# Attention prologue reworked: start order of loads and weight copies, opening PSUM jobs spread among the first max tiles, and the ones fills split between two semaphores

A Trainium2 kernel in raw Bass, reviewed for correctness before it was run.

## The reference

~~~python
import numpy as np
import jax
import jax.numpy as jnp
def _softmax(x, axis=-1):
    return jax.nn.softmax(x, axis=axis)
def _gelu(x):
    return jax.nn.gelu(x, approximate=True)
def _silu(x):
    return jax.nn.silu(x)
def _sigmoid(x):
    return jax.nn.sigmoid(x)
def _layernorm(x, axis=-1, eps=1e-05):
    m = jnp.mean(x, axis=axis, keepdims=True)
    v = jnp.var(x, axis=axis, keepdims=True)
    return (x - m) / jnp.sqrt(v + eps)
def _scatter_add(tgt, idx, src, axis=0):
    return tgt.at[idx].add(src)
def _segment_sum(src, seg, n):
    return jax.ops.segment_sum(src, seg, n)
kernel_name = 'mk_macaron_d1_jaxref_r4_82be6f'
def setup_inputs(seed: int=0):
    np.random.seed(seed)
    _w = jnp.asarray
    def _L0_attn_setup():
        import jax, jax.numpy as jnp
        import numpy as np
        from math import sqrt
        EMBED = 256
        HEADS = 16
        key = jax.random.key(seed)
        k1, k2, k3, k4, k5 = jax.random.split(key, 5)
        x = jax.random.normal(k1, (2, 512, EMBED), dtype=jnp.float32)
        s = 1.0 / sqrt(EMBED)
        W_qkv = jax.random.normal(k2, (EMBED, 3 * EMBED), dtype=jnp.float32) * s
        b_qkv = jax.random.normal(k3, (3 * EMBED,), dtype=jnp.float32) * 0.01
        W_out = jax.random.normal(k4, (EMBED, EMBED), dtype=jnp.float32) * s
        b_out = jax.random.normal(k5, (EMBED,), dtype=jnp.float32) * 0.01
        return {'x': x, 'W_qkv': W_qkv, 'b_qkv': b_qkv, 'W_out': W_out, 'b_out': b_out}
    _L0_attn_in = _L0_attn_setup()
    def _L0_ffn_setup():
        import jax, jax.numpy as jnp
        import numpy as np
        B, T, D = (8, 1024, 256)
        NUM_SLOTS = 64
        TOP_K = 8
        DQ = D // 4
        DH = D // 2
        def _forward(x, slot_init, w1, b1, w2, b2, tau, Wih, Whh, bih, bhh, wq, bq, wk, bk, wv, bv, ln_g, ln_b, wvp, bvp, wo, bo):
            Bx, Tx, Dx = x.shape
            S = jnp.broadcast_to(slot_init[None], (Bx, NUM_SLOTS, Dx)).astype(x.dtype)
            slot_mean = jnp.broadcast_to(S.mean(axis=1, keepdims=True), (Bx, Tx, Dx))
            ctx = jnp.concatenate([x, slot_mean], axis=-1)
            h = jax.nn.gelu(ctx @ w1 + b1, approximate=False)
            route_logits = (h @ w2 + b2) / (jnp.abs(tau) + 0.1)
            topk_vals, topk_idx = jax.lax.top_k(route_logits, TOP_K)
            topk_w = jax.nn.softmax(topk_vals, axis=-1)
            alpha = (jax.nn.one_hot(topk_idx, NUM_SLOTS, dtype=x.dtype) * topk_w[..., None]).sum(axis=-2)
            slot_input = jnp.einsum('bts,btd->bsd', alpha, x)
            denom = alpha.sum(axis=1) + 1e-08
            si = slot_input / denom[..., None]
            gi = si @ Wih.T + bih
            gh = S @ Whh.T + bhh
            i_r, i_z, i_n = jnp.split(gi, 3, axis=-1)
            h_r, h_z, h_n = jnp.split(gh, 3, axis=-1)
            r = jax.nn.sigmoid(i_r + h_r)
            z = jax.nn.sigmoid(i_z + h_z)
            n = jnp.tanh(i_n + r * h_n)
            S_new = (1.0 - z) * n + z * S
            q = S_new @ wq + bq
            k = S_new @ wk + bk
            v = S_new @ wv + bv
            scale = DQ ** (-0.5)
            attn = jax.nn.softmax(jnp.einsum('bsq,btq->bst', q, k) * scale, axis=-1)
            S_comm = jnp.einsum('bst,btd->bsd', attn, v)
            y = S_new + S_comm
            mu = y.mean(axis=-1, keepdims=True)
            var = y.var(axis=-1, keepdims=True)
            y = (y - mu) * jax.lax.rsqrt(var + 1e-05) * ln_g + ln_b
            slot_values = y @ wvp + bvp
            out = jnp.einsum('bts,bsd->btd', alpha, slot_values)
            return out @ wo + bo
        key = jax.random.key(seed)
        ks = jax.random.split(key, 24)
        n = lambda k, shp, s=0.02: jax.random.normal(k, shp, dtype=jnp.float32) * s
        return {'x': jax.random.normal(ks[0], (B, T, D), dtype=jnp.float32), 'slot_init': n(ks[1], (NUM_SLOTS, D)), 'w1': n(ks[2], (2 * D, DH)), 'b1': jnp.zeros((DH,)), 'w2': n(ks[3], (DH, NUM_SLOTS)), 'b2': jnp.zeros((NUM_SLOTS,)), 'tau': jnp.ones((1,)), 'Wih': n(ks[4], (3 * D, D)), 'Whh': n(ks[5], (3 * D, D)), 'bih': jnp.zeros((3 * D,)), 'bhh': jnp.zeros((3 * D,)), 'wq': n(ks[6], (D, DQ)), 'bq': jnp.zeros((DQ,)), 'wk': n(ks[7], (D, DQ)), 'bk': jnp.zeros((DQ,)), 'wv': n(ks[8], (D, D)), 'bv': jnp.zeros((D,)), 'ln_g': jnp.ones((D,)), 'ln_b': jnp.zeros((D,)), 'wvp': n(ks[9], (D, D)), 'bvp': jnp.zeros((D,)), 'wo': n(ks[10], (D, D)), 'bo': jnp.zeros((D,))}
    _L0_ffn_in = _L0_ffn_setup()
    _d = {'L0_attn_x': _L0_attn_in['x'], 'L0_attn_W_qkv': _L0_attn_in['W_qkv'], 'L0_attn_b_qkv': _L0_attn_in['b_qkv'], 'L0_attn_W_out': _L0_attn_in['W_out'], 'L0_attn_b_out': _L0_attn_in['b_out'], 'L0_ffn_slot_init': _L0_ffn_in['slot_init'], 'L0_ffn_w1': _L0_ffn_in['w1'], 'L0_ffn_b1': _L0_ffn_in['b1'], 'L0_ffn_w2': _L0_ffn_in['w2'], 'L0_ffn_b2': _L0_ffn_in['b2'], 'L0_ffn_tau': _L0_ffn_in['tau'], 'L0_ffn_Wih': _L0_ffn_in['Wih'], 'L0_ffn_Whh': _L0_ffn_in['Whh'], 'L0_ffn_bih': _L0_ffn_in['bih'], 'L0_ffn_bhh': _L0_ffn_in['bhh'], 'L0_ffn_wq': _L0_ffn_in['wq'], 'L0_ffn_bq': _L0_ffn_in['bq'], 'L0_ffn_wk': _L0_ffn_in['wk'], 'L0_ffn_bk': _L0_ffn_in['bk'], 'L0_ffn_wv': _L0_ffn_in['wv'], 'L0_ffn_bv': _L0_ffn_in['bv'], 'L0_ffn_ln_g': _L0_ffn_in['ln_g'], 'L0_ffn_ln_b': _L0_ffn_in['ln_b'], 'L0_ffn_wvp': _L0_ffn_in['wvp'], 'L0_ffn_bvp': _L0_ffn_in['bvp'], 'L0_ffn_wo': _L0_ffn_in['wo'], 'L0_ffn_bo': _L0_ffn_in['bo']}
    _x0 = _d['L0_attn_x']
    _d['L0_attn_x'] = jax.random.normal(jax.random.fold_in(jax.random.key(seed), 1), (16, 1024, 256), dtype=_x0.dtype)
    del _x0
    return _d
def reference(L0_attn_x, L0_attn_W_qkv, L0_attn_b_qkv, L0_attn_W_out, L0_attn_b_out, L0_ffn_slot_init, L0_ffn_w1, L0_ffn_b1, L0_ffn_w2, L0_ffn_b2, L0_ffn_tau, L0_ffn_Wih, L0_ffn_Whh, L0_ffn_bih, L0_ffn_bhh, L0_ffn_wq, L0_ffn_bq, L0_ffn_wk, L0_ffn_bk, L0_ffn_wv, L0_ffn_bv, L0_ffn_ln_g, L0_ffn_ln_b, L0_ffn_wvp, L0_ffn_bvp, L0_ffn_wo, L0_ffn_bo):
    def _L0_attn_ref(x, W_qkv, b_qkv, W_out, b_out):
        import jax, jax.numpy as jnp
        import numpy as np
        from math import sqrt
        EMBED = 256
        HEADS = 16
        B, N, E = x.shape
        H = HEADS
        d = E // H
        qkv = x @ W_qkv + b_qkv
        q, k, v = jnp.split(qkv, 3, axis=2)
        q = q.reshape(B, N, H, d)
        k = k.reshape(B, N, H, d)
        v = v.reshape(B, N, H, d)
        energy = jnp.einsum('bqhe,bkhe->bqhk', q, k)
        attn = jax.nn.softmax(energy, axis=-1) / sqrt(E)
        out = jnp.einsum('bihv,bvhd->bihd', attn, v)
        out = out.reshape(B, N, E)
        return out @ W_out + b_out
    def _L0_ffn_ref(x, slot_init, w1, b1, w2, b2, tau, Wih, Whh, bih, bhh, wq, bq, wk, bk, wv, bv, ln_g, ln_b, wvp, bvp, wo, bo):
        import jax, jax.numpy as jnp
        import numpy as np
        B, T, D = (8, 1024, 256)
        NUM_SLOTS = 64
        TOP_K = 8
        DQ = D // 4
        DH = D // 2
        def _forward(x, slot_init, w1, b1, w2, b2, tau, Wih, Whh, bih, bhh, wq, bq, wk, bk, wv, bv, ln_g, ln_b, wvp, bvp, wo, bo):
            Bx, Tx, Dx = x.shape
            S = jnp.broadcast_to(slot_init[None], (Bx, NUM_SLOTS, Dx)).astype(x.dtype)
            slot_mean = jnp.broadcast_to(S.mean(axis=1, keepdims=True), (Bx, Tx, Dx))
            ctx = jnp.concatenate([x, slot_mean], axis=-1)
            h = jax.nn.gelu(ctx @ w1 + b1, approximate=False)
            route_logits = (h @ w2 + b2) / (jnp.abs(tau) + 0.1)
            topk_vals, topk_idx = jax.lax.top_k(route_logits, TOP_K)
            topk_w = jax.nn.softmax(topk_vals, axis=-1)
            alpha = (jax.nn.one_hot(topk_idx, NUM_SLOTS, dtype=x.dtype) * topk_w[..., None]).sum(axis=-2)
            slot_input = jnp.einsum('bts,btd->bsd', alpha, x)
            denom = alpha.sum(axis=1) + 1e-08
            si = slot_input / denom[..., None]
            gi = si @ Wih.T + bih
            gh = S @ Whh.T + bhh
            i_r, i_z, i_n = jnp.split(gi, 3, axis=-1)
            h_r, h_z, h_n = jnp.split(gh, 3, axis=-1)
            r = jax.nn.sigmoid(i_r + h_r)
            z = jax.nn.sigmoid(i_z + h_z)
            n = jnp.tanh(i_n + r * h_n)
            S_new = (1.0 - z) * n + z * S
            q = S_new @ wq + bq
            k = S_new @ wk + bk
            v = S_new @ wv + bv
            scale = DQ ** (-0.5)
            attn = jax.nn.softmax(jnp.einsum('bsq,btq->bst', q, k) * scale, axis=-1)
            S_comm = jnp.einsum('bst,btd->bsd', attn, v)
            y = S_new + S_comm
            mu = y.mean(axis=-1, keepdims=True)
            var = y.var(axis=-1, keepdims=True)
            y = (y - mu) * jax.lax.rsqrt(var + 1e-05) * ln_g + ln_b
            slot_values = y @ wvp + bvp
            out = jnp.einsum('bts,bsd->btd', alpha, slot_values)
            return out @ wo + bo
        return _forward(x, slot_init, w1, b1, w2, b2, tau, Wih, Whh, bih, bhh, wq, bq, wk, bk, wv, bv, ln_g, ln_b, wvp, bvp, wo, bo)
    x = L0_attn_x
    x = x + 0.5 * _L0_ffn_ref(_layernorm(x, axis=-1), L0_ffn_slot_init, L0_ffn_w1, L0_ffn_b1, L0_ffn_w2, L0_ffn_b2, L0_ffn_tau, L0_ffn_Wih, L0_ffn_Whh, L0_ffn_bih, L0_ffn_bhh, L0_ffn_wq, L0_ffn_bq, L0_ffn_wk, L0_ffn_bk, L0_ffn_wv, L0_ffn_bv, L0_ffn_ln_g, L0_ffn_ln_b, L0_ffn_wvp, L0_ffn_bvp, L0_ffn_wo, L0_ffn_bo)
    x = x + _L0_attn_ref(_layernorm(x, axis=-1), L0_attn_W_qkv, L0_attn_b_qkv, L0_attn_W_out, L0_attn_b_out)
    x = x + 0.5 * _L0_ffn_ref(_layernorm(x, axis=-1), L0_ffn_slot_init, L0_ffn_w1, L0_ffn_b1, L0_ffn_w2, L0_ffn_b2, L0_ffn_tau, L0_ffn_Wih, L0_ffn_Whh, L0_ffn_bih, L0_ffn_bhh, L0_ffn_wq, L0_ffn_bq, L0_ffn_wk, L0_ffn_bk, L0_ffn_wv, L0_ffn_bv, L0_ffn_ln_g, L0_ffn_ln_b, L0_ffn_wvp, L0_ffn_bvp, L0_ffn_wo, L0_ffn_bo)
    return x
_drawn_inputs = setup_inputs
def setup_inputs(seed=0):
    import zlib
    import numpy as np
    out = dict(_drawn_inputs(seed))
    spreads = {'L0_ffn_b1': (0.0, 0.8),
     'L0_ffn_b2': (0.0, 0.8),
     'L0_ffn_bih': (0.0, 0.1),
     'L0_ffn_bhh': (0.0, 0.432),
     'L0_ffn_bq': (0.0, 2.0),
     'L0_ffn_bk': (0.0, 2.0),
     'L0_ffn_bv': (0.0, 0.1),
     'L0_ffn_ln_g': (1.0, 0.6),
     'L0_ffn_ln_b': (0.0, 0.8),
     'L0_ffn_bvp': (0.0, 0.1),
     'L0_ffn_bo': (0.0, 0.1)}
    factors = {'L0_attn_b_qkv': 55.081,
     'L0_attn_b_out': 5.844,
     'L0_ffn_slot_init': 8.0,
     'L0_ffn_w1': 8.0,
     'L0_ffn_w2': 8.0,
     'L0_ffn_Wih': 7.372,
     'L0_ffn_Whh': 8.0,
     'L0_ffn_wq': 35.914,
     'L0_ffn_wk': 8.0,
     'L0_ffn_wv': 3.586}
    for name, (base, spread) in spreads.items():
        noise = np.random.default_rng([zlib.crc32(name.encode()), seed]).standard_normal(out[name].shape)
        drawn = base * np.exp(spread * noise) if base else spread * noise
        out[name] = jnp.asarray(drawn.astype(out[name].dtype))
    for name, factor in factors.items():
        out[name] = (out[name] * factor).astype(out[name].dtype)
    return out
~~~

## The kernel before

This version passed the check below.

Parts that the change does not touch are left out, as marked.

~~~python
from contextlib import ExitStack
import concourse.bass as bass
from concourse import mybir
F32 = mybir.dt.float32
BF16 = mybir.dt.bfloat16
ALU = mybir.AluOpType
ACT = mybir.ActivationFunctionType
AX = mybir.AxisListType
P = 128
HALF = 512
EPS = 1e-5
NEG = -3.0e38
class Consts:
    pass
def clear(nc, sems):
    nums = sorted(s.num for s in sems)
    starts = [n for n in nums if n - 1 not in nums]
    with nc.Block() as block:
        @block.sync
        def _(sp):
            for n in starts:
                end = n
# ... lines 23 to 25 left out
def build_setup(nc, ctx, d):
    D, F = d["L0_ffn_w1"].shape[0] // 2, d["L0_ffn_w1"].shape[1]
    S = d["L0_ffn_slot_init"].shape[0]
    G3 = d["L0_ffn_Wih"].shape[0]
    KT, MT = D // P, G3 // P
    c = Consts()
    c.D, c.F, c.S, c.G3, c.KT, c.MT = D, F, S, G3, KT, MT
    def sb(name, shape, dt=F32):
        return ctx.enter_context(nc.sbuf_tensor(name, shape, dt))
# ... lines 35 to 56 left out
    with ExitStack() as own:
        def tmp(name, shape, dt=F32):
            return own.enter_context(nc.sbuf_tensor(name, shape, dt))
        def sem(name):
            return ctx.enter_context(nc.semaphore(name))
# ... lines 62 to 78 left out
        ps = own.enter_context(nc.psum_tensor("ps_setup", [P, 8, HALF], F32))
# ... lines 80 to 93 left out
        def _(sp):
            def load(dst, src):
                sp.dma_start(dst, src).then_inc(loaded, 16)
                n_sync.append(1)
            load(wih[:, :, :], d["L0_ffn_Wih"].rearrange("(m p) d -> p m d", p=P))
# ... lines 99 to 109 left out
        def _(act):
            def load(dst, src):
                act.dma_start(dst, src).then_inc(loaded_act, 16)
                n_act.append(1)
            load(c.wq[:, :, :], d["L0_ffn_wq"].rearrange("(k p) f -> p k f", p=P))
# ... lines 115 to 125 left out
        @block.gpsimd
        def _(pool):
            nc.gpsimd.memset(c.ident[:, :], 0.0).then_inc(filled, 1)
            pool.wait_ge(filled, 1)
            nc.gpsimd.affine_select(out=c.ident[:, :], in_=c.ident[:, :], compare_op=ALU.not_equal, fill=1.0,
                                    base=0, pattern=[[-1, P]], channel_multiplier=1).then_inc(ident_ready, 1)
            nc.gpsimd.memset(c.ones[:, :], 1.0).then_inc(filled, 1)
            nc.gpsimd.memset(c.neg_half[:, :], -0.5).then_inc(filled, 1)
            pool.wait_ge(filled, 3)
        groups = KT * MT * P // HALF
        @block.tensor
# ... lines 137 to 161 left out
        def _(dve):
# ... lines 163 to 180 left out
            src = ps[:, 6, 0:KT * S].rearrange("p (k s) -> p k s", k=KT)
            dve.tensor_copy(c.slots_t[:, :, :], src).then_inc(slots_taken, 1)
            dve.wait_ge(slots_taken, 1)
            dve.tensor_reduce(slot_sum[:, :], c.slots_t[:, :, :], AX.X, ALU.add).then_inc(slots_taken, 1)
# ... lines 185 to 197 left out
def build_ffn(nc, c, tag, x_in, x_out, bo):
    B, T, D = x_in.shape
    S, KT, MT, F = c.S, c.KT, c.MT, c.F
    TT = T // P
    NS = B * S
    PAIRS = B // 2
    R = 4
    def rows(t, b):
        return t[bass.ds(b, 1)].rearrange("a (p t) d -> (a p) t d", t=TT)
    with ExitStack() as ctx:
        def sb(name, shape, dt=F32, on=ctx):
            return on.enter_context(nc.sbuf_tensor(f"{tag}_{name}", shape, dt))
        def sem(name):
            sems.append(ctx.enter_context(nc.semaphore(f"{tag}_{name}")))
# ... lines 212 to 216 left out
        with ExitStack() as own:
# ... lines 218 to 238 left out
            ps_turn = own.enter_context(nc.psum_tensor(f"{tag}_ps_turn", [P, 2, HALF], F32))
            ps_hid = own.enter_context(nc.psum_tensor(f"{tag}_ps_hid", [P, 2, HALF], F32))
            ps_logit = own.enter_context(nc.psum_tensor(f"{tag}_ps_logit", [P, TT, S], F32))
            ps_si = own.enter_context(nc.psum_tensor(f"{tag}_ps_si", [P, HALF], F32))
            ps_at = own.enter_context(nc.psum_tensor(f"{tag}_ps_at", [P, 2, HALF], F32))
# ... lines 244 to 267 left out
            FILLS = KT * T // HALF
            assert FILLS == 4 and TT == 8
            LOW = TT // 2
# ... lines 271 to 281 left out
            def _(sp):
                for r in range(R):
                    sp.dma_start(x_ring[:, r, :, 0:D], rows(x_in, r)).then_inc(x_loaded[r], 16)
                def load(b, q, r, n):
                    if 2 <= n < B - 2:
                        sp.wait_ge(si_ready, b - 1)
                        sp.dma_start(x_ring[:, (r + 2) % R, :, 0:D], rows(x_in, b + 2)).then_inc(x_loaded[(r + 2) % R], 16)
                over_batches(sp, load)
            @block.gpsimd
            def _(pool):
                pool.memset(x_ring[:, :, :, D:D + 1], 1.0).then_inc(ones_set, 1)
                def rsqrt(b):
                    pool.wait_ge(var_ready, b + 1)
                    pool.tensor_tensor(rstd[:, :], var_eps[:, :], c.neg_half[:, 0:TT], ALU.pow).then_inc(rstd_ready, 1)
                rsqrt(0)
                def step(b, q, r, n):
                    if n + 1 < B:
                        pool.wait_ge(xn_high, b + 1)
                        rsqrt(b + 1)
                over_batches(pool, step)
            @block.vector
            def _(dve):
                def statistics(b, r):
                    base = b * (2 * TT)
                    dve.wait_ge(x_loaded[r], b * (16 // R) + (16 - r * (16 // R)))
                    for t in range(TT):
                        dve.bn_stats(stats[:, t, :], x_ring[:, r, t, 0:D]).then_inc(stat_step, 1)
# ... lines 309 to 486 left out
        with ExitStack() as own:
# ... lines 488 to 510 left out
            ps = own.enter_context(nc.psum_tensor(f"{tag}_ps_slot", [P, 8, HALF], F32))
# ... lines 512 to 526 left out
            NH = NS // HALF
# ... lines 528 to 676 left out
            @block.gpsimd
            def _(pool):
                pool.memset(slot_out[:, :, :, :], 0.0).then_inc(out_zero, 1)
                pool.wait_ge(y_var, 1)
                pool.tensor_tensor(rstd[:, :], var_eps[:, :], c.neg_half[:, 0:PAIRS], ALU.pow).then_inc(y_rstd, 1)
            @block.scalar
            def _(act):
# ... lines 684 to 689 left out
                for n, (dst, bias) in enumerate(((q_t, c.bq), (k_t, c.bk))):
                    act.wait_ge(qk_ready, n + 1)
                    act.activation(cols(dst[:, :]), ps[0:S, 4 + 2 * n:6 + 2 * n, :], ACT.Identity,
                                   bias=bias[:, 0:1]).then_inc(qk_taken, 1)
                act.wait_ge(soft_step, 2)
# ... lines 695 to 703 left out
        with ExitStack() as own:
            RP = 4
            xc = sb("xc", [P, RP, 2, TT, D], F32, own)
            ps = own.enter_context(nc.psum_tensor(f"{tag}_ps_back", [P, TT, 2, D], F32))
# ... lines 708 to 716 left out
            def _(sp):
                def step(q, first):
                    for r in range(RP):
                        if not first:
                            sp.wait_ge(stored[r], q * 32)
                        for e in range(2):
                            sp.dma_start(xc[:, r, e], rows(x_in, q * (2 * RP) + (2 * r + e))).then_inc(back_loaded[r], 16)
                over_pairs(sp, step)
            @block.tensor
            def _(pe):
                def step(q, first):
                    for r in range(RP):
                        for t in range(TT):
                            if not (first and r == 0):
                                pe.wait_ge(added, q * (RP * TT) + ((r - 1) * TT + t + 1))
                            pe.matmul(ps[:, t].rearrange("p e d -> p (e d)"),
# ... lines 733 to 747 left out
            def _(act):
                def step(q, first):
                    for r in range(RP):
                        act.wait_ge(added, q * (RP * TT) + (r + 1) * TT)
                        for e in range(2):
                            act.dma_start(rows(x_out, q * (2 * RP) + (2 * r + e)), xc[:, r, e]).then_inc(stored[r], 16)
                over_pairs(act, step)
                for r in range(RP):
                    act.wait_ge(stored[r], PAIRS // RP * 32)
        clear(nc, sems)
def build_attention(nc, c, x_in, x_out, w_qkv, b_qkv, w_out, b_out):
    B, T, D = x_in.shape
    KT, TT = D // P, T // P
    H, DH = 16, D // 16
    GH = 4
    NG = H // GH
    CHUNKS = T // HALF
    GU = GH * TT * CHUNKS
    BU = NG * GU
    AHEAD = GU + 16
    NQ = 4
    Q_PARTS, K_PARTS = (0, 0, 1, 0, 2, 1), (0, 1, 0, 2, 0, 1)
    SR = len(Q_PARTS) * DH
    PREP = 3
    B0 = 2
    QK_AT = [76, GU + 37, 2 * GU + 37, 3 * GU + 37]
    X_AT = 88
    V_AT = [70, 83, 2 * GU + 8, 2 * GU + 14]
    RATE = {"turn_x": 4, "qk": 2 * NG, "v": NG, "turn_max": NG, "turn_o": TT, "turn_ctx": TT, "project": TT}
    def jobs(b):
        out = []
        for qt in range(TT):
            out += [(6 + 8 * qt, "turn_o", TT * (b - 1) + qt), (11 + 8 * qt, "turn_ctx", TT * (b - 1) + qt),
                    (16 + 8 * qt, "project", TT * (b - 1) + qt)]
        for g in range(NG):
            u, G = g * GU, NG * b + g
            out += [(u + 49, "turn_max", G + 1)] + [(QK_AT[g] + 3 * i, "qk", 2 * (G + PREP) + i) for i in range(2)]
        out += [(X_AT + 3 * f, "turn_x", 4 * (b + 1) + f) for f in range(4)]
        out += [(at, "v", NG * b + 2 + i) for i, at in enumerate(V_AT)]
        return sorted(out)
    LIMIT = {k: r * B for k, r in RATE.items()}
    def body_jobs(b):
        return [j for j in jobs(b) if 0 <= j[2] < LIMIT[j[1]]]
    bank_of = {(kind, n % RATE[kind]): 6 + i % 2 for i, (_, kind, n) in enumerate(jobs(B0))}
    opening = [(0, "turn_x", f) for f in range(4)]
    for G in range(PREP):
        opening += [(0, "qk", 2 * G), (0, "qk", 2 * G + 1)] + [(0, "v", G)] * (G < 2)
    opening += [(66, "turn_max", 0)]
    closing = []
    for s in range(TT + 2):
        closing += [(s, kind, TT * (B - 1) + s - lag) for lag, kind in enumerate(("turn_o", "turn_ctx", "project"))
                    if 0 <= s - lag < TT]
    before = {}
    holder = {}
    for _, kind, n in opening + [j for b in range(B) for j in body_jobs(b)] + closing:
        bank = bank_of[kind, n % RATE[kind]]
        before[kind, n] = holder.get(bank)
        holder[bank] = (kind, n)
    with ExitStack() as ctx:
        def sb(name, shape, dt=F32):
            return ctx.enter_context(nc.sbuf_tensor(f"attn_{name}", shape, dt))
        def sem(name):
            sems.append(ctx.enter_context(nc.semaphore(f"attn_{name}")))
            return sems[-1]
        sems = []
        blocks = ExitStack()
        w_qk = sb("w_qk", [P, KT, NG, P])
        b_qk = sb("b_qk", [P, NG])
        w_v = sb("w_v", [P, KT, D])
        b_v = sb("b_v", [P, D])
        w_o = sb("w_o", [P, KT, D])
        b_o = sb("b_o", [P, D])
        x_ln = sb("x_ln", [P, TT, D])
        x_res = sb("x_res", [P, TT, D])
        stats = sb("stats", [P, TT, 6])
# ... lines 823 to 826 left out
        xn_t = sb("xn_t", [P, KT, T])
        qk = sb("qk", [P, T])
        qk_rest = sb("qk_rest", [P, T])
        parts = sb("parts", [P, 3, T], BF16)
        q_rows = sb("q_rows", [SR + 3, NG, GH, T], BF16)
        k_rows = sb("k_rows", [SR + 3, NG, GH, T], BF16)
        v_ones = sb("v_ones", [P, NG, TT, GH, 2 * DH])
        probs = sb("probs", [P, NQ, GH, HALF])
        o_sb = sb("o_sb", [P, NG, T])
        part_max = sb("part_max", [P, 2, GU])
        neg_max = sb("neg_max", [P, 2, GU // 2])
        max_rest = sb("max_rest", [GU // 2, P])
        max_parts = sb("max_parts", [GU // 2, 3, P], BF16)
        sum_inv = sb("sum_inv", [P, 2, H])
        ctx_rows = sb("ctx_rows", [P, 2, D])
        ctx_t = sb("ctx_t", [P, 2, KT, P])
        w_raw = o_sb[:, 0, :].rearrange("p (k n) -> p k n", k=KT)
        ps = ctx.enter_context(nc.psum_tensor("attn_ps", [P, 8, HALF], F32))
        weights_loaded, w_raw_loaded = sem("weights_loaded"), sem("w_raw_loaded")
        w_qk_ready, ones_ready = sem("w_qk_ready"), sem("ones_ready")
        x_loaded, res_loaded, res_ready = sem("x_loaded"), sem("res_loaded"), sem("res_ready")
        stat_step, var_ready, rstd_ready, xn_ready = sem("stat_step"), sem("var_ready"), sem("rstd_ready"), sem("xn_ready")
        ready = {k: sem(f"{k}_ready") for k in RATE}
        taken = {k: sem(f"{k}_taken") for k in RATE if k != "qk"}
        qk_whole, part1_ready = sem("qk_whole"), sem("part1_ready")
        taken["qk"] = part1_ready
        rest_ready, part2_ready, part3_ready = sem("rest_ready"), sem("part2_ready"), sem("part3_ready")
        rows_loaded = [sem(f"rows_loaded{g}") for g in range(NG)]
        max_tile_ready, max_tile_taken = sem("max_tile_ready"), sem("max_tile_taken")
        neg_max_ready, max_split, max_parts_ready = sem("neg_max_ready"), sem("max_split"), sem("max_parts_ready")
        max_loaded = [sem(f"max_loaded{g}") for g in range(NG)]
        scores_ready, exp_done, pv_done, o_taken = sem("scores_ready"), sem("exp_done"), sem("pv_done"), sem("o_taken")
        inv_ready = sem("inv_ready")
        stored = sem("stored")
        block = blocks.enter_context(nc.Block())
# ... lines 862 to 868 left out
                return n
            if rate not in b:
                b[rate] = b["eng"].snap(b[1] * rate)
            return b[rate] + (n - B0 * rate)
        def wait(eng, sem_, b, rate, n):
            if n <= 0:
                assert isinstance(b, int)
                return
            assert isinstance(b, int) or n > rate, (rate, n)
            eng.wait_ge(sem_, value(b, rate, n))
        def rows(t, b, b0, ahead=0):
            at = b if isinstance(b, int) else b[1]
            return t[bass.ds(at + ahead, 1)].rearrange("a (p t) d -> (a p) t d", t=TT)
        @block.sync
        def _(sp):
            sp.dma_start(w_raw, w_qkv[:, 0:2 * D].rearrange("(k p) n -> p k n", p=P)).then_inc(w_raw_loaded, 16)
            sp.dma_start(x_ln[:, :, :], rows(x_in, 0, 0)).then_inc(x_loaded, 16)
            sp.dma_start(w_v[:, :, :], w_qkv[:, 2 * D:3 * D].rearrange("(k p) n -> p k n", p=P)).then_inc(weights_loaded, 16)
            sp.dma_start(w_o[:, :, :], w_out.rearrange("(k p) n -> p k n", p=P)).then_inc(weights_loaded, 16)
            sp.dma_start(b_v[:, :], b_qkv[2 * D:3 * D].partition_broadcast(P)).then_inc(weights_loaded, 16)
            sp.dma_start(b_o[:, :], b_out.partition_broadcast(P)).then_inc(weights_loaded, 16)
            for i in range(2):
                for g in range(NG):
                    src = b_qkv[i * D + g * GH * DH:i * D + (g + 1) * GH * DH].rearrange("(h d o) -> d h o", h=GH, o=1)
                    sp.dma_start(b_qk[i * 64:i * 64 + 64, g:g + 1], src).then_inc(weights_loaded, 16)
            def lay_out(b, b0, G):
                g = G % NG
                wait(sp, part3_ready, b, NG, G + 1)
                wait(sp, part1_ready, b, 2 * NG, 2 * G + 2)
                for dst, order, half in ((q_rows, Q_PARTS, 0), (k_rows, K_PARTS, 1)):
                    for i, part in enumerate(order):
                        sp.dma_start(dst[i * DH:(i + 1) * DH, g, :, :],
                                     parts[half * 64:half * 64 + 64, part, :]).then_inc(rows_loaded[g], 16)
            def max_rows(b, b0, G):
                wait(sp, max_parts_ready, b, NG, G + 1)
                for i in range(3):
                    sp.dma_start(q_rows[SR + i:SR + i + 1, G % NG, :, :],
                                 max_parts[:, i, :]).then_inc(max_loaded[G % NG], 16)
            for G in range(PREP):
                lay_out(0, 0, G)
            max_rows(0, 0, 0)
            def body(b, b0):
                if b0 < B - 1:
                    wait(sp, ready["turn_x"], b, 4, 4 * (b0 + 1))
                    sp.dma_start(x_ln[:, :, :], rows(x_in, b, b0, 1)).then_inc(x_loaded, 16)
                for g in range(NG):
                    G = NG * b0 + g
                    if G + 1 < NG * B:
                        max_rows(b, b0, G + 1)
                    if g == 0:
                        if b0 > 0:
                            wait(sp, taken["project"], b, TT, TT * b0)
                            sp.dma_start(rows(x_out, b, b0, -1), x_res[:, :, :]).then_inc(stored, 16)
                            wait(sp, stored, b, 16, 16 * b0)
                        sp.dma_start(x_res[:, :, :], rows(x_in, b, b0)).then_inc(res_loaded, 16)
                    if G + PREP < NG * B:
                        lay_out(b, b0, G + PREP)
            over_batches(sp, body)
            sp.wait_ge(taken["project"], TT * B)
            sp.dma_start(rows(x_out, B - 1, B - 1), x_res[:, :, :]).then_inc(stored, 16)
            sp.wait_ge(stored, 16 * B)
        @block.gpsimd
        def _(pool):
            pool.memset(v_ones[:, :, :, :, :], 1.0).then_inc(ones_ready, 1)
            def split(b, b0, G):
                wait(pool, qk_whole, b, 2 * NG, 2 * G + 2)
                wait(pool, part1_ready, b, 2 * NG, 2 * G + 2)
                pool.tensor_tensor(qk_rest[:, :], qk[:, :], parts[:, 0, :], ALU.subtract).then_inc(rest_ready, 1)
                wait(pool, part2_ready, b, NG, G + 1)
                pool.tensor_tensor(parts[:, 2, :], qk_rest[:, :], parts[:, 1, :], ALU.subtract).then_inc(part3_ready, 1)
            def rsqrt(b, b0, n):
                wait(pool, var_ready, b, 1, n + 1)
                pool.tensor_tensor(rstd[:, :], var_eps[:, :], c.neg_half[:, 0:TT], ALU.pow).then_inc(rstd_ready, 1)
            rsqrt(0, 0, 0)
            for G in range(PREP):
                split(0, 0, G)
            pool.wait_ge(weights_loaded, 16 * (4 + 2 * NG))
            def body(b, b0):
                if b0 < B - 1:
                    rsqrt(b, b0, b0 + 1)
                for g in range(NG):
                    if NG * b0 + g + PREP < NG * B:
                        split(b, b0, NG * b0 + g + PREP)
                    if g == 1:
                        wait(pool, res_loaded, b, 16, 16 * (b0 + 1))
                        pool.tensor_tensor(x_res[:, :, :], x_res[:, :, :],
                                           b_o[:, :].unsqueeze(1).to_broadcast([P, TT, D]), ALU.add).then_inc(res_ready, 1)
            over_batches(pool, body)
        @block.vector
        def _(dve):
            dve.memset(k_rows[SR:SR + 3, :, :, :], 1.0).then_inc(ones_ready, 1)
            dve.wait_ge(w_raw_loaded, 16)
            for k in range(KT):
                for i in range(2):
                    for g in range(NG):
                        src = w_raw[:, k, i * D + g * 64:i * D + (g + 1) * 64].rearrange("p (h d) -> p d h", h=GH)
                        dst = w_qk[:, k, g, i * 64:(i + 1) * 64].rearrange("p (d h) -> p d h", h=GH)
                        dve.tensor_copy(dst, src).then_inc(w_qk_ready, 1)
            def stat(b, b0, n, t):
                if t == 0:
                    wait(dve, x_loaded, b, 16, 16 * (n + 1))
                dve.bn_stats(stats[:, t, :], x_ln[:, t, :]).then_inc(stat_step, 1)
            def moments(b, b0, n):
                wait(dve, stat_step, b, 2 * TT, 2 * TT * n + TT)
                dve.memset(waited[:, :], 0.0)
                for t in range(TT):
                    dve.bn_aggr(mean_var[:, t, :], stats[:, t, :]).then_inc(stat_step, 1)
                wait(dve, stat_step, b, 2 * TT, 2 * TT * (n + 1))
                dve.tensor_scalar(var_eps[:, :], mean_var[:, :, 1], EPS, None, ALU.add).then_inc(var_ready, 1)
            def normalise(b, b0, n, t):
                if t == 0:
                    wait(dve, rstd_ready, b, 1, n + 1)
                ins = dve.tensor_scalar(x_ln[:, t, :], x_ln[:, t, :], mean_var[:, t, 0:1], rstd[:, t:t + 1],
                                        ALU.subtract, ALU.mult)
                if t == TT - 1:
                    ins.then_inc(xn_ready, 1)
            def values(b, b0, n):
                pair, half = n % NG // 2, n % 2
                bank = ps[:, bank_of["v", n % NG], :].rearrange("p (t g h d) -> p t g h d", t=TT // 2, g=2, h=GH)
                wait(dve, ready["v"], b, NG, n + 1)
                for i in range(2):
                    g = 2 * pair + i
                    bias = b_v[:, g * 64:(g + 1) * 64].rearrange("p (h d) -> p h d", h=GH)
                    last = dve.tensor_tensor(v_ones[:, g, half * (TT // 2):(half + 1) * (TT // 2), :, 0:DH], bank[:, :, i],
                                             bias.unsqueeze(1).to_broadcast([P, TT // 2, GH, DH]), ALU.add)
                last.then_inc(taken["v"], 1)
            def reduce_tile(b, b0, v):
# ... lines 996 to 1002 left out
            def split_max(b, b0, G):
                bank = ps[0:GU // 2, bank_of["turn_max", G % NG], 0:P]
                wait(dve, ready["turn_max"], b, NG, G + 1)
                if G > 0:
                    wait(dve, max_loaded[(G - 1) % NG], b, 48, 48 * ((G - 1) // NG + 1))
                dve.tensor_copy(max_parts[:, 0, :], bank).then_inc(max_split, 1)
                wait(dve, max_split, b, 2 * NG, 2 * G + 1)
                dve.tensor_tensor(max_rest[:, :], bank, max_parts[:, 0, :], ALU.subtract).then_inc(taken["turn_max"], 1)
                wait(dve, taken["turn_max"], b, NG, G + 1)
                dve.tensor_copy(max_parts[:, 1, :], max_rest[:, :]).then_inc(max_split, 1)
                wait(dve, max_split, b, 2 * NG, 2 * G + 2)
# ... lines 1014 to 1018 left out
                dve.reciprocal(sum_inv[:, qt % 2, :], bank[:, :, DH]).then_inc(inv_ready, 1)
                wait(dve, inv_ready, b, TT, n + 1)
                dve.tensor_tensor(ctx_rows[:, qt % 2, :].rearrange("p (h d) -> p h d", h=H), bank[:, :, 0:DH],
                                  sum_inv[:, qt % 2, :].unsqueeze(2).to_broadcast([P, H, DH]), ALU.mult).then_inc(taken["turn_o"], 1)
            def add_out(b, b0, n):
                qt = n % TT
                wait(dve, ready["project"], b, TT, n + 1)
                if qt == 0:
                    wait(dve, res_ready, b, 1, n // TT + 1)
                dve.tensor_tensor(x_res[:, qt, :], ps[:, bank_of["project", qt], 0:D], x_res[:, qt, :],
                                  ALU.add).then_inc(taken["project"], 1)
            uses = {"v": values, "turn_max": split_max, "turn_o": normalise_out, "project": add_out}
            for t in range(TT):
                stat(0, 0, 0, t)
            moments(0, 0, 0)
            for t in range(TT):
                normalise(0, 0, 0, t)
            dve.wait_ge(weights_loaded, 16 * (4 + 2 * NG))
            dve.wait_ge(ones_ready, 2)
            for n in range(2):
                values(0, 0, n)
            for v in range(AHEAD):
                reduce_tile(0, 0, v)
                if v == 67:
                    split_max(0, 0, 0)
            def body(b, b0):
                todo = body_jobs(b0)
                for u in range(BU):
                    v = BU * b0 + u + AHEAD
                    if v < BU * B:
                        reduce_tile(b, b0, v)
                    for at, kind, n in todo:
                        if at == u - 1 and kind in uses:
                            uses[kind](b, b0, n)
                    if b0 < B - 1:
                        for t in range(TT):
                            if u == 30 + 3 * t:
                                stat(b, b0, b0 + 1, t)
                            if u == 69 + 2 * t:
# ... lines 1058 to 1065 left out
        def _(pe):
            def small(b, b0, kind, n):
                key = n % RATE[kind]
                bank = bank_of[kind, key]
                if before[kind, n]:
                    prev, m = before[kind, n]
                    wait(pe, taken[prev], b, RATE[prev], m + 1)
                if kind == "turn_x":
                    if key == 0:
                        wait(pe, xn_ready, b, 1, n // 4 + 1)
                    for j in range(4):
                        k, t = divmod(4 * key + j, TT)
                        last = pe.transpose(ps[:, bank, j * P:(j + 1) * P], x_ln[:, t, k * P:(k + 1) * P], c.ident[:, :])
                elif kind == "qk":
                    G, half = divmod(n, 2)
                    wait(pe, taken["turn_x"], b, 4, 4 * (G // NG + 1))
                    for k in range(KT):
                        last = pe.matmul(ps[:, bank, :], w_qk[:, k, G % NG, :], xn_t[:, k, half * HALF:(half + 1) * HALF],
                                         start=(k == 0), stop=(k == KT - 1))
                elif kind == "v":
                    pair, half = n % NG // 2, n % 2
                    wait(pe, taken["turn_x"], b, 4, 4 * (n // NG + 1))
                    for t in range(TT // 2):
                        for k in range(KT):
                            last = pe.matmul(ps[:, bank, t * P:(t + 1) * P],
                                             xn_t[:, k, (half * (TT // 2) + t) * P:(half * (TT // 2) + t + 1) * P],
                                             w_v[:, k, pair * P:(pair + 1) * P], start=(k == 0), stop=(k == KT - 1))
                elif kind == "turn_max":
                    wait(pe, neg_max_ready, b, NG, n + 1)
                    last = pe.transpose(ps[0:GU // 2, bank, 0:P], neg_max[:, n % 2, :], c.ident[:, :])
# ... lines 1096 to 1109 left out
                last.then_inc(ready[kind], 1)
            def max_tile(b, b0, v):
                G, w = divmod(v, GU)
                h, t, half = w // (TT * CHUNKS), w // CHUNKS % TT, w % CHUNKS
# ... lines 1114 to 1116 left out
                wait(pe, max_tile_taken, b, BU, v - 1)
                pe.matmul(ps[:, v % 2, :], q_rows[0:SR, g, h, t * P:(t + 1) * P],
                          k_rows[0:SR, g, h, half * HALF:(half + 1) * HALF], start=True, stop=True).then_inc(max_tile_ready, 1)
            def score_tile(b, b0, u):
                G, w = divmod(u, GU)
                half, kt, h = w // (TT * GH), w // GH % TT, w % GH
                g = G % NG
                if w == 0:
                    wait(pe, max_loaded[g], b, 48, 48 * (G // NG + 1))
                wait(pe, exp_done, b, BU, u - 1)
                pe.matmul(ps[:, 2 + u % 2, :], k_rows[:, g, h, kt * P:(kt + 1) * P],
                          q_rows[:, g, h, half * HALF:(half + 1) * HALF], start=True, stop=True).then_inc(scores_ready, 1)
            def pv(b, b0, quad, piece):
                window, kt = divmod(quad, TT)
                G = window // CHUNKS
                if piece == 0:
                    wait(pe, exp_done, b, BU, 4 * (quad + 1))
                    if kt == 0:
                        wait(pe, o_taken, b, 2 * NG, window - 1)
                        if window % (2 * CHUNKS) == 0:
                            wait(pe, taken["v"], b, NG, G + 2)
                cols = slice(piece * HALF // 2, (piece + 1) * HALF // 2)
                for h in range(GH):
                    last = pe.matmul(ps[32 * h:32 * h + 32, 4 + window % 2, cols], v_ones[:, G % NG, kt, h, :],
                                     probs[:, quad % NQ, h, cols], start=(kt == 0 and piece == 0), stop=(kt == TT - 1),
                                     skip_group_check=True)
                if piece == 1:
                    last.then_inc(pv_done, 1)
            pe.wait_ge(w_qk_ready, 2 * KT * NG)
            pe.wait_ge(weights_loaded, 16 * (4 + 2 * NG))
            for _, kind, n in opening[:-1]:
                small(0, 0, kind, n)
            pe.wait_ge(ones_ready, 2)
            for v in range(AHEAD):
                if v == opening[-1][0]:
                    small(0, 0, "turn_max", 0)
                max_tile(0, 0, v)
            def body(b, b0):
                todo = body_jobs(b0)
                for u in range(BU):
                    for at, kind, n in todo:
                        if at == u:
                            small(b, b0, kind, n)
                    if BU * b0 + u + AHEAD < BU * B:
                        max_tile(b, b0, BU * b0 + u + AHEAD)
                    score_tile(b, b0, BU * b0 + u)
                    quad = (BU * b0 + u) // 4 - 1
                    if u % 2 == 1 and quad >= 0:
                        pv(b, b0, quad, u % 4 // 2)
            over_batches(pe, body)
            for piece in range(2):
                pv(B - 1, B - 1, BU * B // 4 - 1, piece)
            for _, kind, n in closing:
                small(B - 1, B - 1, kind, n)
        @block.scalar
        def _(act):
            def turned_x(b, b0, n):
                f = n % 4
                wait(act, ready["turn_x"], b, 4, n + 1)
                act.activation(xn_t[:, :, :].rearrange("p k t -> p (k t)")[:, f * HALF:(f + 1) * HALF],
                               ps[:, bank_of["turn_x", f], :], ACT.Identity).then_inc(taken["turn_x"], 1)
            def take_qk(b, b0, n):
                G, half = divmod(n, 2)
                g = G % NG
                cols = slice(half * HALF, (half + 1) * HALF)
                bank = ps[:, bank_of["qk", n % RATE["qk"]], :]
                wait(act, ready["qk"], b, 2 * NG, n + 1)
                wait(act, rest_ready, b, NG, G)
                act.activation(qk[:, cols], bank, ACT.Identity, bias=b_qk[:, g:g + 1]).then_inc(qk_whole, 1)
                if G > 0:
                    wait(act, rows_loaded[(G - 1) % NG], b, 192, 192 * ((G - 1) // NG + 1))
# ... lines 1188 to 1196 left out
            def take_o(b, b0, window):
                wait(act, pv_done, b, BU // 4, TT * (window + 1))
                g, half = window // CHUNKS % NG, window % CHUNKS
                if g == 0 and window >= 2 * NG:
                    wait(act, ready["turn_o"], b, TT, window // (2 * NG) * TT - TT // 2 * (1 - half))
                act.activation(o_sb[:, g, half * HALF:(half + 1) * HALF], ps[:, 4 + window % 2, :],
                               ACT.Identity).then_inc(o_taken, 1)
            uses = {"turn_x": turned_x, "qk": take_qk, "turn_ctx": take_ctx}
            act.wait_ge(weights_loaded, 16 * (4 + 2 * NG))
            for _, kind, n in opening:
                if kind in uses:
                    uses[kind](0, 0, n)
                if kind == "qk" and n % 2:
                    second_part(0, 0, n // 2)
            def body(b, b0):
                todo = body_jobs(b0)
                for u in range(BU):
                    U = BU * b0 + u
                    if u % GH == 0:
                        wait(act, pv_done, b, BU // 4, U // GH - NQ + 1)
                    wait(act, scores_ready, b, BU, U + 1)
                    act.activation(probs[:, U // GH % NQ, u % GH, :], ps[:, 2 + u % 2, :], ACT.Exp).then_inc(exp_done, 1)
                    if u % (TT * GH) == 5 and U >= TT * GH:
                        take_o(b, b0, U // (TT * GH) - 1)
                    for at, kind, n in todo:
                        if at == u - 1 and kind in uses:
                            uses[kind](b, b0, n)
                    for g in range(NG):
                        if u == QK_AT[g] + 9 and NG * b0 + g + PREP < NG * B:
                            second_part(b, b0, NG * b0 + g + PREP)
            over_batches(act, body)
            take_o(B - 1, B - 1, 2 * NG * B - 1)
# ... lines 1229 to 1233 left out
def build_program(nc, d, out):
    x = d["L0_attn_x"]
    x1 = nc.dram_tensor("after_first_ffn", x.shape, F32, kind="Internal").ap()
    x2 = nc.dram_tensor("after_attention", x.shape, F32, kind="Internal").ap()
# ... lines 1238 to 1244 left out
_INS = ["L0_attn_x", "L0_attn_W_qkv", "L0_attn_b_qkv", "L0_attn_W_out", "L0_attn_b_out", "L0_ffn_slot_init", "L0_ffn_w1",
# ... lines 1246 to 1248 left out
def kernel(**inputs):
# ... lines 1250 to 1254 left out
    for name in _INS:
        a = np.ascontiguousarray(inputs[name])
        arrays[f"in_{name}"] = a
        d[name] = nc.dram_tensor(f"in_{name}", a.shape, mybir.dt.from_np(a.dtype), kind="ExternalInput").ap()
    out = nc.dram_tensor("out", inputs["L0_attn_x"].shape, F32, kind="ExternalOutput").ap()
# ... lines 1260 to 1263 left out
~~~

## The change

The prologue of the attention phase should start its first max tiles sooner. The input rows are loaded before the QKV weights, so the layer-norm statistics can begin while the weights are still arriving, and the weight reordering fills the time while GpSimd computes the reciprocal root. The opening projections for head groups 1 and 2 and the second value tile are scheduled among the first 80 max tiles instead of ahead of them. The fills of ones are split and awaited only where their bytes are used.

~~~diff
--- before.py
+++ after.py
@@ -788,12 +788,11 @@
     LIMIT = {k: r * B for k, r in RATE.items()}
     def body_jobs(b):
         return [j for j in jobs(b) if 0 <= j[2] < LIMIT[j[1]]]
     bank_of = {(kind, n % RATE[kind]): 6 + i % 2 for i, (_, kind, n) in enumerate(jobs(B0))}
-    opening = [(0, "turn_x", f) for f in range(4)]
-    for G in range(PREP):
-        opening += [(0, "qk", 2 * G), (0, "qk", 2 * G + 1)] + [(0, "v", G)] * (G < 2)
-    opening += [(66, "turn_max", 0)]
+    opening = [(0, "turn_x", f) for f in range(4)] + [(0, "qk", 0), (0, "qk", 1), (0, "v", 0), (1, "v", 1),
+               (3, "qk", 2), (6, "qk", 3), (30, "qk", 4), (33, "qk", 5), (66, "turn_max", 0)]
+    assert PREP == 3 and AHEAD > 66
     closing = []
     for s in range(TT + 2):
         closing += [(s, kind, TT * (B - 1) + s - lag) for lag, kind in enumerate(("turn_o", "turn_ctx", "project"))
                     if 0 <= s - lag < TT]
@@ -842,9 +841,9 @@
         ctx_t = sb("ctx_t", [P, 2, KT, P])
         w_raw = o_sb[:, 0, :].rearrange("p (k n) -> p k n", k=KT)
         ps = ctx.enter_context(nc.psum_tensor("attn_ps", [P, 8, HALF], F32))
         weights_loaded, w_raw_loaded = sem("weights_loaded"), sem("w_raw_loaded")
-        w_qk_ready, ones_ready = sem("w_qk_ready"), sem("ones_ready")
+        w_qk_ready, ones_ready, v_filled = sem("w_qk_ready"), sem("ones_ready"), sem("v_filled")
         x_loaded, res_loaded, res_ready = sem("x_loaded"), sem("res_loaded"), sem("res_ready")
         stat_step, var_ready, rstd_ready, xn_ready = sem("stat_step"), sem("var_ready"), sem("rstd_ready"), sem("xn_ready")
         ready = {k: sem(f"{k}_ready") for k in RATE}
         taken = {k: sem(f"{k}_taken") for k in RATE if k != "qk"}
@@ -880,10 +879,10 @@
             at = b if isinstance(b, int) else b[1]
             return t[bass.ds(at + ahead, 1)].rearrange("a (p t) d -> (a p) t d", t=TT)
         @block.sync
         def _(sp):
+            sp.dma_start(x_ln[:, :, :], rows(x_in, 0, 0)).then_inc(x_loaded, 16)
             sp.dma_start(w_raw, w_qkv[:, 0:2 * D].rearrange("(k p) n -> p k n", p=P)).then_inc(w_raw_loaded, 16)
-            sp.dma_start(x_ln[:, :, :], rows(x_in, 0, 0)).then_inc(x_loaded, 16)
             sp.dma_start(w_v[:, :, :], w_qkv[:, 2 * D:3 * D].rearrange("(k p) n -> p k n", p=P)).then_inc(weights_loaded, 16)
             sp.dma_start(w_o[:, :, :], w_out.rearrange("(k p) n -> p k n", p=P)).then_inc(weights_loaded, 16)
             sp.dma_start(b_v[:, :], b_qkv[2 * D:3 * D].partition_broadcast(P)).then_inc(weights_loaded, 16)
             sp.dma_start(b_o[:, :], b_out.partition_broadcast(P)).then_inc(weights_loaded, 16)
@@ -928,9 +927,9 @@
             sp.dma_start(rows(x_out, B - 1, B - 1), x_res[:, :, :]).then_inc(stored, 16)
             sp.wait_ge(stored, 16 * B)
         @block.gpsimd
         def _(pool):
-            pool.memset(v_ones[:, :, :, :, :], 1.0).then_inc(ones_ready, 1)
+            pool.memset(v_ones[:, :, :, :, :], 1.0).then_inc(v_filled, 1)
             def split(b, b0, G):
                 wait(pool, qk_whole, b, 2 * NG, 2 * G + 2)
                 wait(pool, part1_ready, b, 2 * NG, 2 * G + 2)
                 pool.tensor_tensor(qk_rest[:, :], qk[:, :], parts[:, 0, :], ALU.subtract).then_inc(rest_ready, 1)
@@ -955,16 +954,8 @@
                                            b_o[:, :].unsqueeze(1).to_broadcast([P, TT, D]), ALU.add).then_inc(res_ready, 1)
             over_batches(pool, body)
         @block.vector
         def _(dve):
-            dve.memset(k_rows[SR:SR + 3, :, :, :], 1.0).then_inc(ones_ready, 1)
-            dve.wait_ge(w_raw_loaded, 16)
-            for k in range(KT):
-                for i in range(2):
-                    for g in range(NG):
-                        src = w_raw[:, k, i * D + g * 64:i * D + (g + 1) * 64].rearrange("p (h d) -> p d h", h=GH)
-                        dst = w_qk[:, k, g, i * 64:(i + 1) * 64].rearrange("p (d h) -> p d h", h=GH)
-                        dve.tensor_copy(dst, src).then_inc(w_qk_ready, 1)
             def stat(b, b0, n, t):
                 if t == 0:
                     wait(dve, x_loaded, b, 16, 16 * (n + 1))
                 dve.bn_stats(stats[:, t, :], x_ln[:, t, :]).then_inc(stat_step, 1)
@@ -1030,16 +1021,26 @@
             uses = {"v": values, "turn_max": split_max, "turn_o": normalise_out, "project": add_out}
             for t in range(TT):
                 stat(0, 0, 0, t)
             moments(0, 0, 0)
+            dve.wait_ge(w_raw_loaded, 16)
+            for k in range(KT):
+                for i in range(2):
+                    for g in range(NG):
+                        src = w_raw[:, k, i * D + g * 64:i * D + (g + 1) * 64].rearrange("p (h d) -> p d h", h=GH)
+                        dst = w_qk[:, k, g, i * 64:(i + 1) * 64].rearrange("p (d h) -> p d h", h=GH)
+                        dve.tensor_copy(dst, src).then_inc(w_qk_ready, 1)
             for t in range(TT):
                 normalise(0, 0, 0, t)
+            dve.memset(k_rows[SR:SR + 3, 0:2, :, :], 1.0).then_inc(ones_ready, 1)
             dve.wait_ge(weights_loaded, 16 * (4 + 2 * NG))
-            dve.wait_ge(ones_ready, 2)
-            for n in range(2):
-                values(0, 0, n)
+            dve.wait_ge(v_filled, 1)
+            values(0, 0, 0)
+            dve.memset(k_rows[SR:SR + 3, 2:NG, :, :], 1.0).then_inc(ones_ready, 1)
             for v in range(AHEAD):
                 reduce_tile(0, 0, v)
+                if v == 2:
+                    values(0, 0, 1)
                 if v == 67:
                     split_max(0, 0, 0)
             def body(b, b0):
                 todo = body_jobs(b0)
@@ -1143,15 +1144,15 @@
                 if piece == 1:
                     last.then_inc(pv_done, 1)
             pe.wait_ge(w_qk_ready, 2 * KT * NG)
             pe.wait_ge(weights_loaded, 16 * (4 + 2 * NG))
-            for _, kind, n in opening[:-1]:
-                small(0, 0, kind, n)
+            for v in range(AHEAD):
+                for at, kind, n in opening:
+                    if at == v:
+                        small(0, 0, kind, n)
+                max_tile(0, 0, v)
             pe.wait_ge(ones_ready, 2)
-            for v in range(AHEAD):
-                if v == opening[-1][0]:
-                    small(0, 0, "turn_max", 0)
-                max_tile(0, 0, v)
+            pe.wait_ge(v_filled, 1)
             def body(b, b0):
                 todo = body_jobs(b0)
                 for u in range(BU):
                     for at, kind, n in todo:
~~~

## The check

The check is the build for the chip, then a run in the instruction-level simulator with its race detector on. The run must end, and the outputs must be finite and agree with the reference within bounds. The ways it can end:

A. it passes
B. a data race: two accesses to the same memory (SBUF, PSUM or DRAM) that nothing orders, a PSUM bank conflict among them
C. a semaphore race: a wait that different increments can meet, or an increment or clear that is not ordered with a wait and can change what the wait sees
D. deadlock or hang: instructions wait on each other for ever, whether the build finds the cycle, the simulator stops, or the run times out
E. NaN or inf turns up in an output or on the way
F. wrong values: finite, but they differ from the reference by more than the check allows
G. a read of memory that was never written or still holds another tile's data, or an access out of bounds
H. the build refuses the kernel: no space, an operand or instruction that the hardware rules do not allow, or a check of the builder such as low-precision accumulation
I. the chip stops the program with an error

## The review, before the run

The numbers are NG=4, GU=64, BU=256, AHEAD=80, SR=96. Steady-state code is untouched, so the risk lies in the opening.

**Banks 6 and 7.** `bank_of` comes from `jobs(B0)`, which has 44 entries with no tied times. Bank 7 holds x0, x2, qk0, v1, qk3, qk4 and turn_max0. Bank 6 holds x1, x3, qk1, v0, qk2 and qk5.
- `before` is built from the new `opening`, and PE issues in that order because the list is sorted by its first field.
- The new edges are v1 after qk0 (`part1_ready` ≥ 1), qk3 after v1 (`taken["v"]` ≥ 2) and qk4 after qk3 (`part1_ready` ≥ 4).
- v0 after qk1, qk2 after v0, qk5 after qk2 and turn_max0 after qk4 are unchanged.
- The last holders are still turn_max0 and qk5, so the body's edges do not move.
- Each refill of a bank waits for its previous reader, which meets the Trainium skill's PSUM page rule of guarding by bank. Max tiles stay in banks 0 and 1.

**Deadlock, the place that deserves the least trust.** PE now mixes waits on ACT and DVE.
- v=0: x0–x3, qk0, qk1 and v0 need only `xn_ready`, ACT's copies and `part1_ready` ≥ 2. Group 0's layout chain needs `second_part(0)`, which ACT runs right after qk1, so it does not need qk2. The first max tile therefore cannot wait on a projection queued behind it.
- v=1: v1 is issued before max tile 1. DVE runs `values(0, 0, 0)`, then reduces tiles 0, 1 and 2, then runs `values(0, 0, 1)`. Max tile 2 needs only `max_tile_taken` ≥ 1.
- v=3: qk2 needs `taken["v"]` ≥ 1, which precedes reduce 0.
- v=6: qk3 needs `taken["v"]` ≥ 2, which follows reduce 2. Tiles 0–5 are already issued, and tile 5 needs reduce 3, which comes after `values(0, 0, 1)`.
- v=30 and v=33: these need `part1_ready` ≥ 4 and ≥ 3. ACT reaches both after `rows_loaded[0]` hits 192.
- v=64: group 1's layout needs qk2, qk3, `second_part(1)` and split 1, none of which sits behind PE.
- v=66: turn_max0 needs `part1_ready` ≥ 5 and the maximum after reduce 63. DVE's `split_max` still follows reduce 67. No cycle appears.

**Fills.** `ones_ready` now has two increments, both from DVE, and one wait for 2. `v_filled` has one increment from GpSimd, and DVE and PE wait for 1. No wait can be met by a wrong subset.
- PE moves its wait behind the 80 max tiles. Those read `q_rows[0:SR]` and `k_rows[0:SR]`, partitions 0–95, while the fills write 96–98.
- The layout DMAs also write only partitions 0–95, so the late memset of groups 2 and 3 overlaps nothing.
- `score_tile` reads all 99 rows, and `pv` reads `v_ones`. Both run only after the two waits.
- DVE waits for `v_filled` before `values` overwrites columns `0:DH`.

**Weights and x.** `x_loaded` and `w_raw_loaded` are separate semaphores, so swapping the two DMAs is harmless. `w_raw` aliases `o_sb`. It is read before `w_qk_ready` reaches 16, and PE waits for that before any work that could lead to `take_o`. The copies now sit between `moments` and `normalise`. `var_ready` is already signalled by then, so GpSimd proceeds, and `normalise` still waits for `rstd_ready`.

**Reuse of qk, qk_rest, parts and xn_t.** ACT's order is unchanged, since v and turn_max are not in its `uses`. The `rest_ready` and `rows_loaded` waits in `take_qk` stand. qk4 and qk5 read `xn_t` later, but its next overwrite follows turn_x of batch 1, which PE issues at u=88.

**Clear and capacity.** `v_filled` goes through `sem()`, so it joins `sems` and is cleared. One more semaphore makes about 49 in this phase.

**Numerics and shapes.** The same operations run on the same data. The two memsets cover groups 0:2 and 2:4 completely, and `values` runs for n=0 and n=1 exactly once.

Chances: A 91%, B 3%, C 1%, D 2%, E 0.5%, F 1%, G 0.5%, H 0.7%, I 0.3%.

Forecast: A

## The result

The version passed the check.

## Which parts matter

Each of these was run through the same check:

- the change without its part at lines 884 to 885 (from `sp.dma_start(w_raw, w_qkv[:, 0:2 * D].rearrange("(k p) n -> p k n", p=`) of the kernel before: passed the check
- the change without its part at lines 1034 to 1153 (from `for t in range(TT):`) of the kernel before: deadlocked ("DeadlockException: Deadlock detected! / simulate(): machine quiescent with 14 timeline(s) still parked — deadlock: /   core 0 I-14729: parked on SemWait { wait: SyncWait { sync_type: semaphore, id: 193, ant_name: Some("attn_turn_x_ready"), wait_mode: sem_ge_imm, wait_value: Some(1), wait_reg: None }, receive_overhead_ns: 8 }")

## Why

The risk was in the opening, where PE now mixes projections with max tiles. Projections wait on ACT and DVE, while max tiles wait on DVE and on the layout DMAs.

**Bank order.** PE, ACT and the `before` chain all follow the one list `opening`, which is sorted by its first field. Bank 7 goes x0, x2, qk0, v1, qk3, qk4, turn_max0. Bank 6 goes x1, x3, qk1, v0, qk2, qk5. Each refill waits in `small` with `wait(pe, taken[prev], b, RATE[prev], m + 1)`, so moving v1 ahead of qk2 and qk3 rewrote the edges by itself. An unsorted list could have made `before` name a holder that PE issues later (not run).

**v1 against qk3.** In code order, PE issues v1 before tile 1 and qk3 before tile 6. qk3 waits for `taken["v"]` ≥ 2, which `values(0, 0, 1)` gives after DVE reduces tile 2. Tiles 0 to 5 are already issued by then, and tile 5 needs only four tiles reduced. With `if v == 6` on DVE instead, reducing tile 6 would need a tile that PE issues only after qk3, and qk3 would need that very `values` call: a cycle (not run).

**Group 1's rows.** Tile 64 is the first of group 1 and needs qk2 and qk3, issued at 3 and 6. A qk3 placed at 65 would stand behind the tile that needs its result (not run). The wait itself is in lines left out of `max_tile`.

**Fills.** The two DVE memsets cover groups 0:2 and 2:4 of `k_rows[SR:SR + 3]` and raise `ones_ready` to 2. GpSimd alone raises `v_filled`. Max tiles read partitions 0 to 95 only, so PE can wait after the 80 tiles. `score_tile`, which reads all 99 rows, and `pv`, which reads `v_ones`, run later. DVE waits for `v_filled` before `values` overwrites the ones in columns `0:DH`. With that wait, GpSimd's memset cannot race with the values.

**Load order.** The run with the two DMAs back in their old order passed. That agrees with the code, since `x_loaded` and `w_raw_loaded` are separate semaphores and DVE waits for each. The swap carries no correctness.

**The run that deadlocked.** It removed the new DVE and PE code but kept the deletions elsewhere. The weight copies were gone from DVE's start and absent after `moments`, so nothing raised `w_qk_ready`. In code order PE stands at `pe.wait_ge(w_qk_ready, 2 * KT * NG)`, which is 16, before its first `small`. ACT stands in `turned_x`, waiting for the first `turn_x`. ACT therefore waits for PE, and PE waits for copies that do not exist. This fits the reported wait on `attn_turn_x_ready` for 1. By the code DVE would also stop: its restored `dve.wait_ge(ones_ready, 2)` has no increment left, as the early memset is gone and GpSimd now raises `v_filled`. The message does not print those two waits.

**Not settled.** That run shows that the deletions cannot stand without the new DVE and PE code. It does not test the new trip numbers 1, 3, 6, 30 and 33, which rest on the counts here and in the review and on the passing run. No run shows whether the opening became faster.

## On a chip

No chip run is shown, so the gain in time and the behaviour under real engine timing are open. The Trainium skill's PSUM page says two engines in one bank and quadrant at once raise an error and can return wrong data; the code guards each refill of banks 6 and 7 with a `taken` wait, so that ordering does not depend on simulated timing.

## The review in hindsight

The forecast of A was right. The deciding step was the trip-by-trip count in the deadlock paragraph: "v=6: qk3 needs `taken["v"]` ≥ 2, which follows reduce 2. Tiles 0–5 are already issued". It set PE's issue order against DVE's, a place where the new interleaving could close a cycle. Rebuilding `bank_of` and both bank chains before that gave the right list of new edges.

The line on the swapped DMAs, "separate semaphores, so swapping the two DMAs is harmless", is confirmed by the run with that part left out.

One phrase is loose. For v=64 the review says that group 1's needs include qk2 and qk3, "none of which sits behind PE". Both are PE work; what matters is that PE issued them at 3 and 6, before tile 64. The conclusion stands.

## What to carry to other kernels

When producer work is interleaved with a stream of tiles on an in-order engine, list each inserted job's wait and check that what satisfies it needs no tile issued after that job. When a fill or a copy moves and its semaphore is split, count increments against waits at both the old place and the new one. The run with half of the move left out deadlocked, which the code explains by waits left with no increment.
